# A change to a kernel

A Trainium2 kernel in Tile. Each change is traced through the code before it is run; then its result is given, and at the end why.

## The inputs

From the reference program:

~~~python
kernel_name = 'mk_conv_seq_d2_conv_nchw128_68a323'
~~~

The reference program's inputs, by name, type and shape:

~~~text
x: float32 [4, 128, 128, 128]
L0_conv_ln1_g: float32 [128]
L0_conv_ln1_b: float32 [128]
L0_conv_w_qkv: float32 [128, 384]
L0_conv_w_out: float32 [128, 128]
L0_conv_b_out: float32 [128]
L0_conv_ln2_g: float32 [128]
L0_conv_ln2_b: float32 [128]
L0_conv_w_p0: float32 [128, 256]
L0_conv_b_p0: float32 [256]
L0_conv_dw_k: float32 [256, 1, 5, 5]
L0_conv_bn_g: float32 [256]
L0_conv_bn_b: float32 [256]
L0_conv_w_p2: float32 [256, 128]
L0_conv_b_p2: float32 [128]
L1_conv_w1: float32 [128, 128, 3, 3]
L1_conv_w2: float32 [128, 128, 3, 3]
L1_conv_gamma1: float32 [128]
L1_conv_beta1: float32 [128]
L1_conv_gamma2: float32 [128]
L1_conv_beta2: float32 [128]
~~~

## The kernel

This version passes the check below. Parts that the changes do not touch are left out, as marked.

~~~python
from contextlib import ExitStack, nullcontext
import concourse.bass as bass
import concourse.tile as tile
from concourse import bass_isa, mybir
from concourse.masks import make_identity
from concourse._compat import with_exitstack
F32 = mybir.dt.float32
F8 = mybir.dt.float8e4
AF = mybir.ActivationFunctionType
ALU = mybir.AluOpType
AX = mybir.AxisListType
P = 128
HEADS = 4
HD = P // HEADS
RS = 16
STEP = RS - 2
NR = (P - RS) // STEP + 1
NT = RS * RS
RB = 4
LB = 8
NBLK = P // RB
NU2 = NBLK // 2
QW = P + 2
LN_EPS = 1e-5
BN_EPS = 1e-5
ROUND = 12582912.0
N_TAPS = 25
MAX_SCORE = 64.0
GR = 8
# ... lines 30 to 39 stand in the diff
@with_exitstack
def layers(
    ctx: ExitStack,
    tc: tile.TileContext,
    safe: bool,
    flag: bass.AP,
    x: bass.AP,
    ln1_g: bass.AP,
    ln1_b: bass.AP,
    w_qkv: bass.AP,
    w_out: bass.AP,
    b_out: bass.AP,
    ln2_g: bass.AP,
    ln2_b: bass.AP,
    w_p0: bass.AP,
    b_p0: bass.AP,
    dw_k: bass.AP,
    bn_g: bass.AP,
    bn_b: bass.AP,
    w_p2: bass.AP,
    b_p2: bass.AP,
    w1: bass.AP,
    w2: bass.AP,
    gamma1: bass.AP,
    beta1: bass.AP,
    gamma2: bass.AP,
    beta2: bass.AP,
    out: bass.AP,
):
    nc = tc.nc
    B = x.shape[0]
    PSUM = bass.MemoryType.PSUM
    tag = "s" if safe else "f"
    const = ctx.enter_context(tc.tile_pool(name=f"const_{tag}", bufs=1))
    dram = ctx.enter_context(
# ... lines 75 to 85 stand in the diff
    def vector(v, name):
        n = v.shape[0] // P
        t = vectors[:, used[0] : used[0] + n]
        used[0] += n
        nc.sync.dma_start(out=t, in_=v.rearrange("(h p) -> p h", p=P))
        return t
    nc.scalar.preload_act_table_set("natural_log_exp_and_others")
# ... lines 93 to 102 left out
    g1, b1 = vector(ln1_g, "g1"), vector(ln1_b, "b1")
# ... lines 104 to 106 left out
    g2, b2 = vector(ln2_g, "g2"), vector(ln2_b, "b2")
    wp0 = const.tile([P, 2, P], F32, name="wp0")
    nc.sync.dma_start(out=wp0, in_=w_p0.rearrange("p (h m) -> p h m", h=2))
    bp0 = vector(b_p0, "bp0")
    with (
        tc.tile_pool(name=f"prep_{tag}", bufs=1) as prep,
        tc.tile_pool(name=f"ps_p_{tag}", bufs=1, space=PSUM) as ps_p,
    ):
        center = prep.tile([P, P], F32, name="center")
        nc.vector.tensor_scalar(center, ident, -1.0 / P, None, ALU.add)
# ... lines 117 to 119 left out
        nc.tensor.matmul(pb[:, 0:1], wqkv[:, :P], b1, start=True, stop=True)
        nc.vector.tensor_copy(qb, pb[:, 0:1])
        bv = prep.tile([P, 1], F32, name="bv")
        nc.tensor.matmul(pb[:, 1:2], wqkv[:, 2 * P :], b1, start=True, stop=True)
        nc.vector.tensor_copy(bv, pb[:, 1:2])
        nc.tensor.matmul(pb[:, 2:3], wo, bv, start=True, stop=True)
        nc.vector.tensor_tensor(bo, pb[:, 2:3], bo, ALU.add)
        for h in range(2):
            nc.tensor.matmul(pb[:, 3 + h : 4 + h], wp0[:, h, :], b2, start=True, stop=True)
        nc.vector.tensor_tensor(bp0, pb[:, 3:5], bp0, ALU.add)
        nc.vector.tensor_scalar(wqkv, wqkv, g1, None, ALU.mult)
        nc.vector.tensor_scalar(wp0, wp0, g2, None, ALU.mult)
        for w in (wqkv, wp0.rearrange("p h m -> p (h m)")):
            n = w.shape[1]
            pw = ps_p.tile([P, 3 * P], F32, name="pw")
            nc.tensor.matmul(pw[:, :n], center, w, start=True, stop=True)
            nc.vector.tensor_copy(w, pw[:, :n])
    quad = const.tile([P, HEADS], F32, name="quad")
    nc.vector.tensor_reduce(quad, ident.rearrange("p (q d) -> p q d", d=32), AX.X, ALU.add)
    bands = [(b, i) for b in range(B) for i in range(NR)]
    units = [(b, 0, NG) for b in range(B - 1)] + [(B - 1, g, n) for g, n in ((0, 8), (8, 4), (12, 4))]
    sctx = ctx.enter_context(ExitStack())
# ... lines 142 to 151 stand in the diff
        )
        rp, op = pool("rp", 2), pool("op", 2)
        y2p = pool("y2p", 1)
        work, dev, xnp, xfp = pool("work", 1), pool("dev", 2), pool("xnp", 3), pool("xfp", 2)
        rowp = pool("rowp", 4, space=bass.MemoryType.DRAM)
        small = pool("small", 6)
        ps_s, ps_o, ps_m = (pool(n, k, space=PSUM) for n, k in (("ps_s", 1), ("ps_o", 1), ("ps_m", 3)))
# ... lines 159 to 247 stand in the diff
            ks = const.tile([P, 1], F32, name=f"kscale{n}")
            wq.append(q)
            kscale.append(ks)
            held = {}
            def load():
                held["w"] = scratch(9 * P)
                nc.sync.dma_start(out=held["w"], in_=w)
            def largest():
# ... lines 256 to 258 left out
                store(row[0:1, :P].rearrange("a p -> p a"), am)
            def spread():
                row = held["row"]
                held["am"] = dev.tile([P, 256], F32, name="rstd")[:, :P]
                nc.sync.dma_start(out=held["am"], in_=bass.AP(row.tensor, row.offset, [[0, P], [1, P]]))
            def scales():
                alpha = held["alpha"] = small.tile([P, 1], F32, name="alpha", bufs=2)
                nc.vector.tensor_reduce(alpha, held["am"], AX.X, ALU.max)
                nc.vector.tensor_scalar(alpha, alpha, 1e-12, None, ALU.add)
# ... lines 268 to 274 left out
            def to_int():
                nc.vector.tensor_scalar(held["w"], held["w"], ROUND, None, ALU.add)
# ... lines 277 to 283 left out
            return [load, largest, spread, clip_all, widen, to_int, to_f8]
# ... lines 285 to 291 left out
        def normalise(src, n, sel=None):
# ... lines 293 to 298 left out
                ps = ps_m.tile([P, 2, 256], F32, name="pm")
# ... lines 300 to 337 left out
            def scaled():
                xn = held.pop("xn")
                halves = [xn[:, hh * n // 2 : (hh + 1) * n // 2] for hh in range(2)]
                for hh, t in enumerate(halves):
                    by = held["all"][hh].rearrange("p q w -> p (q w)") if sel is not None else t
# ... lines 343 to 345 left out
        def store(out, in_):
            stores.append((out, in_))
        def flush(n, engine=nc.sync):
            for out, in_ in stores[:n]:
                engine.dma_start(out=out, in_=in_)
            del stores[:n]
# ... lines 352 to 385 left out
        def ln1_chunks(t, sel=None):
            chunks = []
            for at, (r, n) in enumerate(row_blocks(t)):
# ... lines 389 to 400 left out
                def project(m, hh, r=r, n=n // 2, held=held):
                    r = r + hh * n
                    pm = ps_m.tile([P, 512], F32, name="pm")
# ... lines 404 to 415 left out
        def post_begin(t):
            b, i = bands[t]
            rows = RS if i == NR - 1 else STEP
# ... lines 419 to 428 left out
        def post_chunks(t, sel=None):
            b, i = bands[t]
            chunks = []
            for at, (r, n) in enumerate(finished(t)):
# ... lines 433 to 436 left out
                def project(hh, r=r, n=n, at=at, held=held):
                    if hh == 0:
                        held["xf"] = xfp.tile([P, LB * P], F32, name="xf")
                    px = slice(hh * n // 2 * P, (hh + 1) * n // 2 * P)
                    pm = ps_m.tile([P, 512], F32, name="pm")
                    po = pm[:, : n // 2 * P]
                    product(po, wo, rows_of(ob[t], r + hh * n // 2, n // 2))
                    nc.vector.scalar_tensor_tensor(
                        held["xf"][:, px], po, bo, xr[t, at][:, px], ALU.add, ALU.add
                    )
                    if hh:
                        row = i * STEP + r
                        cut = min(n, GR - row % GR)
                        for a, z in ((0, cut), (cut, n)):
                            if z > a:
                                g, ro = divmod(row + a, GR)
                                store(
                                    xf_d[b].rearrange("p (h o g c) -> p h o g c", h=2, o=GR, c=P)[
                                        :, g // 8, ro : ro + z - a, g % 8, :
                                    ],
                                    held["xf"][:, a * P : z * P].rearrange("p (r c) -> p r c", c=P),
                                )
                def second(held=held, scaled=scaled):
                    held["xn"] = scaled()
                def p0(h, hh, r=r, n=n // 2, held=held):
                    row = i * STEP + r + hh * n
                    pm = ps_m.tile([P, 512], F32, name="pm")
# ... lines 464 to 586 stand in the diff
            def late(k):
                if k < early:
                    load(k, 2, 2, 0)
                    load(k, 1, 3, 1)
# ... lines 591 to 629 stand in the diff
            S = {}
            def begin():
                ob[t] = op.tile([P, RS, P], F32, name="ob")
            def queries(j, hs, r=0, n=RS):
                return qs[t][hs, r : r + n, j * STEP : j * STEP + RS]
            def region(src, j):
                return src[t][:, j].rearrange("p r c -> p (r c)")
            def values_in(j):
                two = range(j, min(j + 2, NR))
                pv = ps_m.tile([P, 2, 2, P], F32, name="pm")
                for m in range(len(two)):
# ... lines 641 to 645 left out
                nc.scalar.copy(v[:, : len(two)], pv[:, : len(two)])
                for m in range(len(two)):
                    S["v", j + m] = v[:, m]
            def scores(j):
                sc = [ps_s.tile([P, 2, 2, NT], F32, name=f"sc{p}") for p in range(2)]
                for kc in range(2):
                    for h in range(HEADS):
                        hs = slice(h * HD, (h + 1) * HD)
                        nc.tensor.matmul(
                            sc[h // 2][:, h % 2, kc, :].rearrange("p (r c) -> p r c", c=RS),
                            region(kr, j)[hs, kc * P : (kc + 1) * P], queries(j, hs),
# ... lines 657 to 659 left out
                for p in range(2):
                    pt = att.tile([P, 2, 2, NT], F32, name="pt")
                    nc.scalar.activation(pt, sc[p], AF.Exp)
                    S["pt", j].append(pt)
            def halves(j):
                S["sm", j] = []
                for p in range(2):
                    sm = sums.tile([P, 2, NT], F32, name=f"sm{p}")
                    pt = S["pt", j][p]
                    add = nc.vector.tensor_tensor if p else nc.gpsimd.tensor_tensor
                    add(sm, pt[:, :, 0, :], pt[:, :, 1, :], ALU.add)
                    S["sm", j].append(sm)
            def scores_safe(j):
# ... lines 673 to 677 left out
                for h in range(HEADS):
                    hs = slice(h * HD, (h + 1) * HD)
                    sc = ps_s.tile([P, 2, 2, NT], F32, name=f"sc{h % 2}")
# ... lines 681 to 706 left out
            def values(j):
                pt, v = S.pop(("pt", j)), S.pop(("v", j))
                po = ps_o.tile([P, 2, NT], F32, name="po")
                for kc in range(2):
                    for h in range(HEADS):
                        hs = slice(h * HD, (h + 1) * HD)
# ... lines 713 to 716 left out
                if not safe:
                    sm = S.pop(("sm", j))
                    for h in range(HEADS):
                        hs = slice(h * HD, (h + 1) * HD)
# ... lines 721 to 730 left out
                else:
                    rd = sums.tile([P, NT], F32, name="rd")
                    nc.vector.reciprocal(rd, po[:, 1, :])
# ... lines 734 to 737 left out
                if j:
                    seam = o[:, :, j * STEP : j * STEP + 2]
                    nc.gpsimd.tensor_tensor(seam, seam, part, ALU.add)
# ... lines 741 to 744 left out
        def beside(t, sel=None):
            one = list(early) if t else ln1_chunks(1)
            early[:] = ln1_chunks(t + 2) if t + 2 < T else []
            two = post_chunks(t - 1, sel) if t else []
            had = len(todo)
            if t >= 2:
                b, i = bands[t - 2]
                if i == NR - 1 and b < B - 1:
                    todo.extend(conv_steps(b))
                    share[0] = NR if b < B - 2 else 5
                elif b == B - 1 and i == 4:
                    todo.extend(conv_steps(B - 1))
                    share[0] = 2
                elif b == B - 1 and i == 6:
                    todo.extend(conv_steps(B))
                    share[0] = 1
            fresh = len(todo) > had
            n = len(todo) // share[0] if fresh else -(-len(todo) // max(share[0], 1))
            conv = [todo.pop(0) for _ in range(n)]
            share[0] -= 1
            a1, a2 = one if one else ([None] * 9,) * 2
            b1, b2 = two if two else ([None] * 11,) * 2
            if t == T:
                return [
                    *conv, *left, *b1[:2], *b2[:2], b1[2], b1[3], b2[2], b2[3], b1[4], b2[4], b1[5], b2[5],
                    b1[6], *b1[7:], b2[6], *b2[7:],
                ]
# ... lines 772 to 778 stand in the diff
            x2 = lambda: fetch(t, 1)
# ... lines 780 to 801 stand in the diff
                if s:
                    n = len(stores)
# ... lines 804 to 810 stand in the diff
            todo += one[n : n + 1] + two[max(n - 1, 0) : n]
        todo += band_matrices()
        share[0] = NR + 1
        for blk in row_blocks(0):
            xb[0, blk[0]] = load_rows(xp, "xt", 0, *blk)
        bng, bnb = vector(bn_g, "bng"), vector(bn_b, "bnb")
# ... lines 817 to 821 left out
        with nullcontext() if safe else tc.manual_schedule(engines=MANUAL):
            ln1_begin(0)
            sel = selector(scratch(4 * P))
            for steps in zip(*ln1_chunks(0, sel)):
                run(steps)
            last = None
            for t in range(T):
                flush(len(stores))
                scores, halves, values_in, values = attention(t)
                if t + 1 < T:
# ... lines 832 to 837 stand in the diff
                    halves(j)
                    if j == 0 and t:
                        post_begin(t - 1)
                    run(side[1])
                    if j % 2 == 0:
                        values_in(j)
# ... lines 844 to 847 left out
            assert not todo
            flush(len(stores))
            post_begin(T - 1)
            bctx.close()
            pools = [actx.enter_context(tc.tile_pool(name=f"late{n}_{tag}", bufs=n)) for n in (1, 2)]
            run(left)
            left.clear()
            flush(len(stores))
            rest = conv_rest(len(units) - 1, pools[0], pools[0], pools[1])
            run(beside(T, selector(pools[0].tile([P, 4 * P], F32, name="sel"))))
            flush(len(stores))
            rest()
    def affine(mean, var, n, gamma, beta, name):
        rs = const.tile([P, n], F32, name=f"rs{name}")
        nc.vector.tensor_scalar(rs, var, BN_EPS, None, ALU.add)
# ... lines 863 to 869 left out
    def batchnorm(st, gamma, beta, ks, times, name):
# ... lines 871 to 874 left out
        at = B * NBLK - 8
# ... lines 876 to 880 left out
        def most():
            nc.vector.bn_aggr(mv, st[:, :at, :].rearrange("p c s -> p (c s)"))
            half = at * RB * P / 2.0
# ... lines 884 to 902 left out
    with (
        nullcontext() if safe else tc.manual_schedule(engines=MANUAL),
        tc.tile_pool(name=f"bn0_{tag}", bufs=1) as bn0,
        tc.tile_pool(name=f"ps_q_{tag}", bufs=1, space=PSUM) as ps_q,
    ):
        nk = NCK * 2 * 4
# ... lines 909 to 936 left out
    if not safe:
        with (
            tc.tile_pool(name="prep2", bufs=1) as prep,
            tc.tile_pool(name="ps_p2", bufs=1, space=PSUM) as ps_p,
# ... lines 941 to 969 left out
    st1 = const.tile([P, B * NBLK, 6], F32, name="st1")
    st2 = const.tile([P, B * NBLK, 6], F32, name="st2")
# ... lines 972 to 979 left out
    U = 2 * RB * P
    units = [(b, h * GR + (k - 1) % GR) for b in range(B) for h in range(2) for k in range(GR)]
    conv_units = [(b, k) for b in range(B) for k in range(2 * GR)]
# ... lines 983 to 989 left out
    def conv3x3(pool, n, w):
        b, k = conv_units[n]
        pc = pool.tile([P, 2, RB, P], F32, name="pc")
        for h in range(2):
            for t in range(9):
                dy, dx = divmod(t, 3)
                r = first_row(k % GR + dy - 1) + k // GR * 8 + h * RB
                nc.tensor.matmul(
                    pc[:, h], w[:, t, :], q1[b][:, r : r + RB, dx : dx + P],
                    start=(t == 0), stop=(t == 8),
                )
        return pc.rearrange("p h r c -> p h (r c)")
    def stats_of(st, n, pc):
        for h in range(2):
            nc.vector.bn_stats(st[:, 2 * n + h, :], pc[:, h])
# ... lines 1005 to 1012 left out
    def gelu_stage():
        with (
            tc.tile_pool(name="ld", bufs=3) as ld,
            tc.tile_pool(name="bw", bufs=2) as bw,
            tc.tile_pool(name="ps_b", bufs=2, space=PSUM) as ps_b,
            tc.tile_pool(name="ps_c", bufs=2, space=PSUM) as ps_c,
        ):
            loaded, stores = {}, []
            def load(n):
                b, k = units[n]
                cv = ld.tile([P, 2, U], F32, name="cv")
                nc.sync.dma_start(
                    out=cv,
                    in_=cv_d[b][k // GR].rearrange("(h p) m g x -> p h (m g x)", p=P)[:, :, pixels(k % GR)],
                )
                loaded[n] = [cv]
# ... lines 1029 to 1033 left out
            def gelus(n):
                for px in (slice(0, U // 2), slice(U // 2, U)) if n == 0 else (slice(0, U),):
                    cv = loaded[n][0][:, :, px]
                    for h in range(2):
                        nc.scalar.activation(
                            cv[:, h], cv[:, h], AF.Gelu, bias=sh0[:, h : h + 1], scale=sc0[:, h : h + 1]
                        )
                    nc.scalar.activation(cv, cv, AF.Gelu)
            def second_projection(n):
                b, k = units[n]
                cv, xf = loaded.pop(n)
                pb = ps_b.tile([P, 2, RB * P], F32, name="pb")
                for m in range(2):
                    px = slice(m * RB * P, (m + 1) * RB * P)
                    for h in range(2):
                        nc.tensor.matmul(
                            pb[:, m], wp2[:, h, :], cv[:, h, px], start=(h == 0), stop=(h == 1)
                        )
                y = bw.tile([P, U], F32, name="y")
                by_phase = lambda t, e: t.rearrange("p (n e) -> p e n", e=NC)[:, 2 * e : 2 * e + 2]
                for e in range(2):
                    nc.vector.scalar_tensor_tensor(
                        by_phase(y, e), pb[:, e].rearrange("p (e n) -> p e n", e=2), bp2, by_phase(xf, e),
                        ALU.add, ALU.add,
                    )
                a = bw.tile([P, U], F32, name="a")
                nc.gpsimd.tensor_scalar(a, y, 1.0, 0.0, ALU.min, ALU.max)
                stores.append((id_d[b][:, pixels(k)], y))
                return a
            def quantise(n, a):
                b, k = units[n]
                nc.vector.tensor_scalar(a, a, 15.0, ROUND, ALU.mult, ALU.add)
                to_int(rows_in(q1[b], k), a)
            def keep(n, pc):
                b, k = conv_units[n]
                c = c1_s[:, pixels(k)] if b == B - 1 else bw.tile([P, U], F32, name="c1")
                nc.scalar.copy(c, pc.rearrange("p h n -> p (h n)"))
                if b < B - 1:
                    stores.append((c1_d[b][:, pixels(k)], c))
            for n in range(2):
                load(n)
            for n in range(2):
                load_xf(n)
# ... lines 1077 to 1083 stand in the diff
                while stores:
                    out_, in_ = stores.pop(0)
                    nc.sync.dma_start(out=out_, in_=in_)
# ... lines 1087 to 1099 stand in the diff
                nc.sync.dma_start(out=out_, in_=in_)
    def last_stages():
        with (
            tc.tile_pool(name="fp", bufs=3) as fp,
            tc.tile_pool(name="zp", bufs=4) as zp,
            tc.tile_pool(name="idp", bufs=8) as idp,
            tc.tile_pool(name="ps_d", bufs=4, space=PSUM) as ps_d,
        ):
            firsts, idt = {}, {}
            order = [
                m for k in range(NU2)
                for m in (*range((B - 1) * k, (B - 1) * (k + 1)), (B - 1) * NU2 + k)
            ]
            def load_first(n):
                b, k = units[n]
                if b == B - 1:
                    firsts[n] = c1_s[:, pixels(k)]
                else:
                    firsts[n] = fp.tile([P, U], F32, name="c1l")
                    nc.sync.dma_start(out=firsts[n], in_=c1_d[b][:, pixels(k)])
            def load_id(at):
                b, k = conv_units[order[at]]
                idt[at] = idp.tile([P, U], F32, name="idt")
                nc.sync.dma_start(out=idt[at], in_=id_d[b][:, pixels(k)])
# ... lines 1124 to 1130 stand in the diff
                    load_id(n // 4)
                if n < len(units):
                    a = firsts.pop(n)
                    parts = (slice(0, RB), slice(RB, 2 * RB)) if n == 0 else (slice(0, 2 * RB),)
# ... lines 1135 to 1144 stand in the diff
                    b, k = units[n]
                    for h in parts:
                        px = slice(h.start * P, h.stop * P)
                        nc.vector.tensor_scalar(a[:, px], a[:, px], 15.0, ROUND, ALU.min, ALU.add)
                        to_int(rows_in(q1[b], k)[:, h], a[:, px])
                if n == len(units) - 1:
                    most2()
            sc2, sh2 = rest2()
            stores = []
            for at, n in enumerate(order):
                b, k = conv_units[n]
                pc = conv3x3(ps_d, n, wq[1]).rearrange("p h n -> p (h n)") if b < B - 1 else c1_s[:, pixels(k)]
                z = zp.tile([P, U], F32, name="z")
                nc.scalar.activation(z, pc, AF.Identity, bias=sh2, scale=sc2)
                nc.vector.tensor_tensor(z, z, idt.pop(at), ALU.add)
                if at + 8 < len(order):
                    load_id(at + 8)
                nc.sync.dma_start(
                    out=out[b, :, k // GR * 64 + k % GR : k // GR * 64 + 64 : GR, :],
# ... lines 1164 to 1168 left out
def conv_seq_kernel(tc: tile.TileContext, *args: bass.AP):
    nc = tc.nc
    with tc.tile_pool(name="flag", bufs=1) as fp:
# ... lines 1172 to 1182 left out
def kernel(**inputs):
# ... lines 1184 to 1190 left out
    for name in _INS:
# ... lines 1192 to 1197 left out
        args.append(nc.dram_tensor(f"in_{name}_dram", a.shape, _mybir.dt.from_np(a.dtype), kind="ExternalInput").ap())
    args.append(nc.dram_tensor("out_0_dram", tuple(inputs["x"].shape), _mybir.dt.float32, kind="ExternalOutput").ap())
# ... lines 1200 to 1203 left out
~~~

## The check

Each version is built for the chip and then run in the instruction-level simulator with its race detector on. The run must end, and the outputs must be finite and agree with the reference within bounds. A version can fail by a data race, a semaphore race, a deadlock, NaN or inf, wrong values, a read of memory that it has not written, or a refusal by the build. The simulator fills memory that was never written with NaN and refuses most reads of bytes that still belong to an earlier tile. Tile gives a tile its slot at its first write; tiles of one tag take their slots in the order in which the code first writes them, while other ready work may be reordered; a deadlock over slots is found when the kernel is built. The race detector takes semaphore waits and drains, with what follows from them, as order. Queue order serves between TensorE's matmuls and transposes, except in the row-tile case below; on another engine it does not order a compute instruction's write after an earlier compute instruction's read, whatever the distance. It also counts as data races, when nothing orders them, two engines on one PSUM bank and 32-partition quadrant, reads included; two matmuls from different row tiles of one tiling mode into one bank and quadrant; and two Pool instructions in which different Q7 cores both read or both write the same 16 partitions, the cores being counted from each operand's start partition. A wait on an engine's compute instruction covers its earlier compute instructions. Most reads of SBUF or PSUM bytes last written under another tensor's name are refused, padding included.

## Change 1, to the kernel above

~~~diff
--- before.py
+++ after.py
@@ -30,10 +30,10 @@
 NG = P // GR
 NC = 4
 CW = P // NC
-CX = CW + 1
-KD = NC * (GR + 4)
+IW = P // 2
+KD = 2 * (GR + 4)
+NS = 16
 NCK = 8
-LAG = 4
 MANUAL = {mybir.EngineType.PE, mybir.EngineType.Activation, mybir.EngineType.DVE, mybir.EngineType.SP}
 def row_chunks(start, stop, n=RB):
     return [(r, min(n, stop - r)) for r in range(start, stop, n)]
@@ -75,11 +75,11 @@
         tc.tile_pool(name=f"dram_{tag}", bufs=1, space=bass.MemoryType.DRAM)
     )
     xf_d = [dram.tile([P, P * P], F32, name=f"xf_d{b}") for b in range(B)]
-    y2_d = [dram.tile([NC * GR, 2 * P, NG + 1, CX], F32, name=f"y2_d{b}") for b in range(B)]
+    y2_d = [dram.tile([2 * GR, 2 * P, NG + 1, IW], F32, name=f"y2_d{b}") for b in range(B)]
     cv_d = [dram.tile([2, 2 * P, 32, NG // 2, CW], F32, name=f"cv_d{b}") for b in range(B)]
-    dw_d = dram.tile([2 * NCK, KD, 2, 16 * 32], F32, name="dw_d")
-    pad_d = dram.tile([2 * GR + 3, 2 * NC + 3, 2 * P], F32, name="pad_d")
-    band_d = dram.tile([32, 2, KD, 2 * P], F32, name="band_d")
+    dw_d = dram.tile([NS, 4, 32, 4, 4 * 32], F32, name="dw_d")
+    pad_d = dram.tile([3 * GR - 1, 11, 2 * P], F32, name="pad_d")
+    band_d = dram.tile([32, 4, 32, 2 * P], F32, name="band_d")
     c1_d = [dram.tile([P, P * P], F32, name=f"c1_d{b}") for b in range(B - 1)]
     id_d = [dram.tile([P, P * P], F32, name=f"id_d{b}") for b in range(B)]
     vectors, used = const.tile([P, 24], F32, name="vectors"), [0]
@@ -142,10 +142,9 @@
     stp = sctx.enter_context(tc.tile_pool(name=f"st0_{tag}", bufs=1))
     st0 = stp.tile([P, NCK, 2, 4, len(units), 6], F32, name="st0")
     mvp = stp.tile([P, 2, NCK * 2 * 4], F32, name="mvp")
-    def chunk_stats(k):
-        flat = st0[:, k].rearrange("p a j n s -> p (a j) (n s)")
-        for m in range(8):
-            nc.vector.bn_aggr(mvp[:, :, 8 * k + m], flat[:, m, :])
+    def channel_stats(at):
+        flat = st0.rearrange("p k a j n s -> p (k a j) (n s)")
+        nc.vector.bn_aggr(mvp[:, :, at], flat[:, at, :])
     with ExitStack() as actx:
         pool = lambda name, bufs, **k: actx.enter_context(
             tc.tile_pool(name=f"{name}_{tag}", bufs=bufs, **k)
@@ -159,89 +158,87 @@
         bctx = actx.enter_context(ExitStack())
         pool = lambda name, bufs: bctx.enter_context(tc.tile_pool(name=f"{name}_{tag}", bufs=bufs))
         xp, yp, sums = pool("xp", 2), pool("yp", 2), pool("sums", 1)
-        up, cp = pool("up", 3), pool("cp", 2)
+        up, wp, cp = pool("up", 3), pool("wp", 4), pool("cp", 4)
         att, attn_t, attn_v = pool("att", 2 if safe else 4), pool("attn_t", 2), pool("attn_v", 2)
-        y2t = [[y2p.tile([P, RB, NC * CX], F32, name=f"y2_{h}{n}") for n in range(2)] for h in range(2)]
-        for t in (*y2t[0], *y2t[1]):
-            nc.gpsimd.memset(t, 0.0)
+        y2t = [[y2p.tile([P, RB, 2, IW], F32, name=f"y2_{h}{n}") for n in range(2)] for h in range(2)]
         stores = []
         xb, xr, yr, qs, kr, ob = {}, {}, {}, {}, {}, {}
         def scratch(n):
-            return up.tile([P, 4 * (NG + 1) * CX], F32, name="u")[:, :n]
+            return up.tile([P, 2 * NG * IW], F32, name="u")[:, :n]
         def band_matrices():
             held = {}
             def zeros():
-                zero = scratch(48 * CX)
+                zero = scratch(24 * IW)
                 nc.gpsimd.memset(zero, 0.0)
                 held["taps"] = taps = scratch(2 * P)[:N_TAPS]
                 nc.sync.dma_start(out=taps, in_=dw_k.rearrange("c o i j -> (o i j) c"))
-                n = (2 * GR + 3) * (2 * NC + 3) * 2 * P // P
+                n = (3 * GR - 1) * 11 * 2 * P // P
                 nc.sync.dma_start(
                     out=pad_d.rearrange("y x c -> (y x c)").rearrange("(p n) -> p n", p=P),
                     in_=zero[:, :n],
                 )
                 held["zero"] = zero
             def edges(b):
-                step = (NG + 1) * CX
-                for m, n, g in ((0, 2 * NC, 0), (2 * NC, 6 * NC, NG)):
+                step = (NG + 1) * IW
+                for m, n, g in ((0, 4, 0), (4, 2 * GR - 4, NG)):
                     n = 2 * n
                     nc.sync.dma_start(
                         out=bass.AP(
-                            y2_d[b].tensor, y2_d[b][m, 0, g, 0:1].offset, [[n * step, P], [step, n], [1, CX]]
+                            y2_d[b].tensor, y2_d[b][m, 0, g, 0:1].offset, [[n * step, P], [step, n], [1, IW]]
                         ),
-                        in_=held["zero"][:, : n * CX].rearrange("p (n x) -> p n x", x=CX),
+                        in_=held["zero"][:, : n * IW].rearrange("p (n x) -> p n x", x=IW),
                     )
             def padded_taps():
                 for dy in range(5):
                     nc.sync.dma_start(
-                        out=pad_d[GR - 1 + dy, NC - 1 : NC + 4, :],
+                        out=pad_d[GR - 1 + dy, 3:8, :],
                         in_=held["taps"][5 * dy : 5 * dy + 5, :],
                     )
-            def by_outputs(ro, a):
+            def by_outputs(ro):
                 for eo in range(NC):
                     nc.sync.dma_start(
-                        out=band_d[NC * ro + eo].rearrange("s (r a e) c -> a s r (e c)", a=2, e=2)[a],
+                        out=band_d[NC * ro + eo].rearrange("s (r e) c -> s r (e c)", e=2),
                         in_=bass.AP(
                             pad_d.tensor,
-                            pad_d[GR - 1 - ro, NC - 1 + 2 * (1 - a) - eo, 0:1].offset,
-                            [[NC * 2 * P, 2], [(2 * NC + 3) * 2 * P, GR + 4], [1, 4 * P]],
+                            pad_d[GR - 1 - ro, 3 - eo, 0:1].offset,
+                            [[2 * 2 * P, 4], [11 * 2 * P, 16], [1, 4 * P]],
                         ),
                     )
-            def load(c, s):
-                by_m = scratch(32 * 64)[:KD].rearrange("p (m c) -> p m c", m=32)
+            def load(i):
+                held[i] = by_m = scratch(32 * 64).rearrange("p (m c) -> p m c", m=32)
                 nc.sync.dma_start(
-                    out=by_m, in_=band_d[:, s, :, c : c + 64].rearrange("m p c -> p m c")
-                )
-                held[c, s] = by_m
-            def turn(c, s, half):
+                    out=by_m,
+                    in_=band_d[:, :, :, 64 * i : 64 * i + 64].rearrange("m s p c -> (s p) m c"),
+                )
+            def turn(i, half):
                 if half == 0:
-                    held["c"] = scratch(32 * 64)[:KD]
-                by_m, by_c = held[c, s], held["c"]
+                    held["c"] = scratch(32 * 64)
+                by_m, by_c = held[i], held["c"]
                 nc.vector.tensor_copy(
                     by_c[:, half * 1024 : half * 1024 + 1024].rearrange("p (c m) -> p m c", m=32),
                     by_m[:, :, 32 * half : 32 * half + 32],
                 )
                 if half:
-                    del held[c, s]
-                    nc.sync.dma_start(
-                        out=dw_d[c // 16 : (c + 64) // 16, :, s, :].rearrange("k p n -> p k n"),
-                        in_=by_c.rearrange("p (k n) -> p k n", n=16 * 32),
-                    )
+                    del held[i]
+                    for sh in range(4):
+                        nc.sync.dma_start(
+                            out=dw_d[:, i, :, sh, :].rearrange("k p n -> p k n"),
+                            in_=by_c[32 * sh : 32 * sh + 32].rearrange("p (k n) -> p k n", k=NS),
+                        )
             def several(*steps):
                 def run_all():
                     for s in steps:
                         s()
                 return run_all
             each = lambda f, args: [lambda a=a: f(*a) for a in args]
-            pieces = [(c, s) for c in range(0, 2 * P, 64) for s in range(2)]
             steps = [zeros, *each(edges, [(b,) for b in range(B)]), padded_taps, lambda: None]
-            steps += each(by_outputs, [(ro, a) for ro in range(GR) for a in range(2)])
-            steps += [lambda: None, lambda: load(*pieces[0])]
-            for n, p in enumerate(pieces):
+            steps += each(by_outputs, [(ro,) for ro in range(GR)])
+            steps += [lambda: None, lambda: load(0)]
+            for i in range(4):
                 steps.append(
-                    several(lambda p=p: turn(*p, 0), *each(load, pieces[n + 1 : n + 2]))
-                )
-                steps.append(lambda p=p: turn(*p, 1))
+                    several(lambda i=i: turn(i, 0), *each(load, [(i + 1,)] if i < 3 else []))
+                )
+                steps.append(lambda i=i: turn(i, 1))
             return steps
         def quantised(n, w):
             q = const.tile([P, 9, P], F8, name=f"wq{n}")
@@ -464,123 +461,124 @@
                     product(pm[:, : n * P], wp0[:, h, :], held["xn"][hh])
                     y = y2t[h].pop(0)
                     y2t[h].append(y)
-                    to = y[:, :n].rearrange("p r (a f x) -> p r a f x", a=2, x=CX)
-                    by = pm[:, : n * P].rearrange("p (r x a f) -> p r a f x", r=n, a=2, f=2)
                     nc.scalar.activation(
-                        to[:, :, 0, :, :CW], by[:, :, 0], AF.Identity, bias=bp0[:, h : h + 1]
-                    )
-                    nc.vector.tensor_scalar(
-                        to[:, :, 1, :, 1:], by[:, :, 1], bp0[:, h : h + 1], None, ALU.add
+                        y[:, :n],
+                        pm[:, : n * P].rearrange("p (r c e) -> p r e c", r=n, e=2),
+                        AF.Identity, bias=bp0[:, h : h + 1],
                     )
                     cut = min(n, GR - (row + 2) % GR)
                     for a, z in ((0, cut), (cut, n)):
                         if z > a:
                             g, r0 = divmod(row + 2 + a, GR)
                             store(
-                                y2_d[b][NC * r0 : NC * (r0 + z - a), h * P : (h + 1) * P, g, :].rearrange(
-                                    "q p x -> p q x"
+                                y2_d[b][2 * r0 : 2 * (r0 + z - a), h * P : (h + 1) * P, g, :].rearrange(
+                                    "m p x -> p m x"
                                 ),
-                                y[:, a:z].rearrange("p r (q x) -> p (r q) x", x=CX),
+                                y[:, a:z].rearrange("p r e x -> p (r e) x"),
                             )
                 chunks.append(
                     [lambda p=project: p(0), lambda p=project: p(1), squares, variance, deviation, spread, second]
                     + [lambda p=p0, h=h, hh=hh: p(h, hh) for hh in range(2) for h in range(2)]
                 )
             return chunks
-        def weights(wt, k, jj, n, dma):
-            for half in range(2):
-                dma(
-                    out=wt[64 * half : 64 * half + KD].rearrange("p s c m -> p s (c m)"),
-                    in_=dw_d[2 * k + half, :, :, 256 * jj : 256 * (jj + n)],
-                )
-        def depthwise(outs, wt, ut, n):
-            for j in range(n // 4):
-                for s in range(2):
-                    for half in range(2):
-                        hs = slice(64 * half, 64 * half + KD)
-                        for q in range(4):
-                            c = 4 * j + q
-                            nc.tensor.matmul(
-                                outs[half][32 * q : 32 * q + 32, j],
-                                wt[hs, s, c, :], ut[hs, c, : outs[half].shape[2], s : s + CW],
-                                start=(s == 0), stop=(s == 1),
-                            )
+        def depthwise(outs, wt, ut):
+            for s, (a, z) in ((1, (0, CW)), (0, (1, CW)), (3, (0, CW - 1)), (2, (0, CW))):
+                for i in range(4):
+                    hs = slice(32 * i, 32 * i + KD)
+                    for q in range(4):
+                        nc.tensor.matmul(
+                            outs[i][32 * q : 32 * q + 32, :, a:z],
+                            wt[hs, s, q, :], ut(q)[hs, :, 2 * a + s - 1 : 2 * z + s - 2 : 2],
+                            start=(s == 1), stop=(s == 2),
+                        )
         def fetch_input(ut, b, g, ch, below):
             n, ng = ut.shape[1:3]
-            rows = 4 if below else GR
-            for half in range(2):
-                to = ut[64 * half + NC * GR * below : 64 * half + NC * (GR * below + rows)]
-                src = y2_d[b][0 : NC * rows, ch + 16 * half : ch + 16 * half + n]
-                if ng > NG:
-                    m = (n * ng - below) * CX
+            m = 8 if below else 2 * GR
+            for i in range(4):
+                at = 32 * i + 2 * GR * below
+                c = 64 * i + ch
+                nc.sync.dma_start(
+                    out=ut[at : at + m].rearrange("p c g x -> p c (g x)"),
+                    in_=y2_d[b][:m, c : c + n, g + below : g + below + ng].rearrange("p c g x -> p c (g x)"),
+                )
+        def results(b, g, ng, i, k):
+            gh = -(-ng // 8)
+            return bass.AP(
+                cv_d[b].tensor,
+                cv_d[b][g // 8, 64 * i + 4 * k, 0, g % 8, 0:1].offset,
+                [[8 * CW, P], [2 * P * 32 * 8 * CW, gh], [1, ng // gh * CW]],
+            )
+        def stat(i, k, n):
+            return st0.rearrange("p k a j n s -> p (k a j) n s")[:, NS * i + k, n, :]
+        def conv_steps(n):
+            b, g0, ng = units[n]
+            nk = max(1, 8 // ng)
+            nu = max(1, ng // 8)
+            ahead = {16: 1, 8: 3, 4: 2}[ng]
+            steps, U, W = [], {}, {}
+            def load(at):
+                k = nk * at
+                W[at] = []
+                for m in range(nk):
+                    wt = wp.tile([P, 4, 4, 32], F32, name="w")
                     nc.sync.dma_start(
-                        out=to.rearrange("p c g x -> p (c g x)")[:, :m],
-                        in_=bass.AP(src.tensor, src.offset + below * CX, [src.ap[0], [1, m]]),
+                        out=wt.rearrange("p s c m -> p (s c m)"), in_=dw_d[k + m].rearrange("i p s n -> (i p) (s n)")
                     )
-                else:
-                    nc.sync.dma_start(
-                        out=to.rearrange("p c g x -> p c (g x)"),
-                        in_=src[:, :, g + below : g + below + ng].rearrange("p c g x -> p c (g x)"),
+                    W[at].append(wt)
+                nc_ = 4 * nk // nu
+                U[at] = []
+                for m in range(nu):
+                    ut = scratch(nc_ * ng * IW).rearrange("p (c g x) -> p c g x", c=nc_, g=ng)
+                    U[at].append(ut)
+                    for below in range(2):
+                        fetch_input(ut, b, g0, 4 * k + nc_ * m, below)
+            def products(at):
+                us, ws = U.pop(at), W.pop(at)
+                nc_ = 4 * nk // nu
+                sc = [ps_s.tile([P, 2, 2, NT], F32, name=f"sc{p}") for p in range(2)]
+                w = ng * CW
+                banks = [
+                    sc[i // 2][:, i % 2].rearrange("p a n -> p (a n)")[:, : nk * w] for i in range(4)
+                ]
+                for m in range(nk):
+                    depthwise(
+                        [t[:, m * w : (m + 1) * w].rearrange("p (g x) -> p g x", x=CW) for t in banks],
+                        ws[m],
+                        lambda q: us[(4 * m + q) // nc_][:, (4 * m + q) % nc_],
                     )
-        def conv_steps(n, ahead=2):
-            b, g0, ng = units[n]
-            nc_ = min(8, 64 // ng)
-            tiles = [(k, jj, c) for k in range(NCK) for jj in range(2) for c in range(0, 8, nc_)]
-            steps, U, W = [], {}, {}
-            nj = nc_ // 4
-            def load(at):
-                k, jj, c = tiles[at]
-                if c == 0:
-                    W[k, jj] = up.tile([P, 2, 8, 32], F32, name="w")
-                    weights(W[k, jj], k, jj, 1, nc.sync.dma_start)
-                gl = NG + 1 if ng == NG else ng
-                U[at] = ut = scratch(nc_ * gl * CX).rearrange("p (c g x) -> p c g x", c=nc_, g=gl)
-                for below in range(2):
-                    fetch_input(ut, b, g0, 32 * k + 8 * jj + c, below)
-            def products(at):
-                k, jj, c0 = tiles[at]
-                ut, wt = U.pop(at), W[k, jj]
-                pc = [ps_m.tile([P, nj, ng, CW], F32, name="pm") for _ in range(2)]
-                depthwise(pc, wt[:, :, c0:], ut, nc_)
-                for half in range(2):
-                    cv = cp.tile([P, nj, ng, CW], F32, name=f"c{half}")
-                    nc.scalar.copy(
-                        cv.rearrange("p j g x -> p (j g x)"), pc[half].rearrange("p j g x -> p (j g x)")
-                    )
-                    for j in range(nj):
-                        nc.vector.bn_stats(
-                            st0[:, k, half, 2 * jj + c0 // 4 + j, n, :], cv[:, j].rearrange("p g x -> p (g x)")
-                        )
-                        ch = 32 * k + 16 * half + 8 * jj + c0 + 4 * j
+                for i in range(4):
+                    cv = cp.tile([P, 2 * NT], F32, name="c")[:, : nk * w]
+                    (nc.vector.tensor_copy if i // 2 else nc.scalar.copy)(cv, banks[i])
+                    for m in range(nk):
+                        k = nk * at + m
+                        cm = cv[:, m * w : (m + 1) * w]
+                        nc.vector.bn_stats(stat(i, k, n), cm)
                         gh = -(-ng // 8)
-                        store(
-                            bass.AP(
-                                cv_d[b].tensor,
-                                cv_d[b][g0 // 8, ch, 0, g0 % 8, 0:1].offset,
-                                [[8 * CW, P], [2 * P * 32 * 8 * CW, gh], [1, ng // gh * CW]],
-                            ),
-                            cv[:, j].rearrange("p (h g) x -> p h (g x)", h=gh),
-                        )
+                        store(results(b, g0, ng, i, k), cm.rearrange("p (h n) -> p h n", h=gh))
             def begin():
                 for at in range(ahead):
                     load(at)
             steps.append(begin)
-            for at in range(len(tiles)):
+            for at in range(NS // nk):
                 def one(at=at):
-                    if at + ahead < len(tiles):
-                        load(at + ahead)
+                    if at not in U:
+                        load(at)
                     products(at)
+                    if at + ahead < NS // nk:
+                        later.append(lambda: load(at + ahead) if at + ahead not in U else None)
                 steps.append(one)
             return steps
         def conv_rest(n, w_t, u_t, c_t):
             b, g0, ng = units[n]
-            early = 3
+            early, nk = 2, 4
             def load(k, g, m, below):
-                fetch_input(U[k][:, :, g : g + m], b, g0 + g, 32 * k, below)
-            U = [u_t.tile([P, 16, ng, CX], F32, name=f"u{k}") for k in range(NCK)]
-            W = [w_t.tile([P, 2, 16, 32], F32, name=f"w{k}") for k in range(NCK)]
-            for k in range(NCK):
-                weights(W[k], k, 0, 2, nc.gpsimd.dma_start)
+                fetch_input(U[k][:, :, g : g + m], b, g0 + g, 4 * nk * k, below)
+            U = [u_t.tile([P, 4 * nk, ng, IW], F32, name=f"u{k}") for k in range(NS // nk)]
+            W = w_t.tile([P, NS, 4, 4, 32], F32, name="wr")
+            nc.gpsimd.dma_start(
+                out=W.rearrange("p k s c m -> p k (s c m)"),
+                in_=dw_d.rearrange("k i p s n -> (i p) k (s n)"),
+            )
             for k in range(early):
                 load(k, 0, 2, 0)
                 load(k, 0, 1, 1)
@@ -591,39 +589,44 @@
                 else:
                     load(k, 0, 4, 0)
                     load(k, 0, 4, 1)
-            def step(k):
-                sc = ps_s.tile([P, 2, 2, NT], F32, name=f"sc{k % 2}")
-                pc = [
-                    sc[:, half].rearrange("p a n -> p (a n)").rearrange("p (j g x) -> p j g x", j=4, g=ng)
-                    for half in range(2)
-                ]
-                depthwise(pc, W[k], U[k], 16)
-                for half in range(2):
-                    cv = c_t.tile([P, 4, ng, CW], F32, name=f"c{half}")
-                    nc.scalar.copy(
-                        cv.rearrange("p j g x -> p (j g x)"), pc[half].rearrange("p j g x -> p (j g x)")
+            def step(at):
+                w = ng * CW
+                if at % 2:
+                    banks = [ps_m.tile([P, 512], F32, name="pm") for _ in range(3)]
+                    banks.append(ps_o.tile([P, 2, NT], F32, name="po").rearrange("p a n -> p (a n)"))
+                else:
+                    sc = [ps_s.tile([P, 2, 2, NT], F32, name=f"sc{p}") for p in range(2)]
+                    banks = [sc[i // 2][:, i % 2].rearrange("p a n -> p (a n)") for i in range(4)]
+                for m in range(2):
+                    k = 2 * at + m
+                    depthwise(
+                        [t[:, m * w : (m + 1) * w].rearrange("p (g x) -> p g x", x=CW) for t in banks],
+                        W[:, k], lambda q: U[k // nk][:, 4 * (k % nk) + q],
                     )
-                    for j in range(4):
-                        nc.vector.bn_stats(
-                            st0[:, k, half, j, n, :], cv[:, j].rearrange("p g x -> p (g x)")
-                        )
-                    engine = (nc.sync, nc.scalar)[half]
-                    engine.dma_start(
+                for i in range(4):
+                    cv = c_t.tile([P, 2, w], F32, name=f"c{i}")
+                    (nc.vector.tensor_copy if i // 2 else nc.scalar.copy)(
+                        cv.rearrange("p m n -> p (m n)"), banks[i][:, : 2 * w]
+                    )
+                    for m in range(2):
+                        nc.vector.bn_stats(stat(i, 2 * at + m, n), cv[:, m])
+                    k = 2 * at
+                    (nc.scalar if i // 2 else nc.sync).dma_start(
                         out=bass.AP(
                             cv_d[b].tensor,
-                            cv_d[b][g0 // 8, 32 * k + 16 * half, 0, g0 % 8, 0:1].offset,
-                            [[8 * CW, P], [4 * 32 * 8 * CW, 4], [1, ng * CW]],
+                            cv_d[b][g0 // 8, 64 * i + 4 * k, 0, g0 % 8, 0:1].offset,
+                            [[8 * CW, P], [4 * 32 * 8 * CW, 2], [1, w]],
                         ),
-                        in_=cv.rearrange("p j g x -> p j (g x)"),
+                        in_=cv,
                     )
+                for i in range(4):
+                    for m in range(2):
+                        channel_stats(NS * i + 2 * at + m)
             def run_all():
-                for k in range(4):
+                for k in range(NS // nk):
                     late(k)
-                for k in range(NCK):
-                    step(k)
-                    chunk_stats(k)
-                    if k + 4 < NCK:
-                        late(k + 4)
+                for at in range(NS // 2):
+                    step(at)
             return run_all
         def attention(t):
             b, i = bands[t]
@@ -772,7 +775,7 @@
             c = [[] for _ in range(NR)]
             d = [[] for _ in range(NR)]
             twice = len(conv) > NR
-            for j in sorted((1, 3, 5, 7, 8, 4, 6, 2, 0)[: len(conv)]):
+            for j in sorted((0, 4, 8, 6, 2, 1, 5, 3, 7)[: len(conv)]):
                 c[j] = [conv.pop(0)]
                 d[j] = [conv.pop(0)] if twice and j and conv else []
             x1 = lambda: fetch(t, 0)
@@ -780,22 +783,25 @@
             f, left[:] = list(left), b2[7:]
             s1 = early[0][0] if early else None
             plan = [
-                ([a1[1]], [], f, [*c[0], a1[2]]),
+                ([a1[1]], [], [*c[0], *f], [a1[2]]),
                 ([], [a1[3], *c[1]], [], [a2[0]]),
-                ([a2[1]], [a1[4]], b1[:2], [*c[2], a2[2]]),
+                ([a2[1]], [a1[4]], [*c[2], *b1[:2]], [a2[2]]),
                 ([], [a2[3], *c[3]], [], [b1[2]]),
-                ([b1[3]], [a2[4]], [*a1[5:], *b2[:2]], [*c[4], b1[4]]),
+                ([b1[3]], [a2[4]], [*c[4], *a1[5:], *b2[:2]], [b1[4]]),
                 ([], [b1[5], *c[5]], [], [b2[2]]),
-                ([b2[3]], [b1[6]], a2[5:], [*c[6], b2[4]]),
+                ([b2[3]], [b1[6]], [*c[6], *a2[5:]], [b2[4]]),
                 ([], [b2[5], x1, *c[7]], [], []),
-                ([], [b2[6], x2], b1[7:], [*c[8], s1]),
+                ([], [b2[6], x2], [*c[8], *b1[7:]], [s1]),
             ]
             if t == 0:
                 plan[0] = ([], [], [], [*c[0], *a1[:3]])
             if t <= NR:
                 left[:] = [*b1[9:], *b2[7:]]
                 full = (f[:3], f[3:], b1[:2], a1[5:7], a1[7:], b2[:2], a2[5:7], a2[7:], b1[7:9])
-                plan = [(one, two, w, four) for (one, two, three, four), w in zip(plan, full)]
+                plan = [
+                    (one, two, [*(c[j] if j % 2 == 0 and j + t else []), *w], four)
+                    for j, ((one, two, three, four), w) in enumerate(zip(plan, full))
+                ]
             return [(one, two, three, four + d[j]) for j, (one, two, three, four) in enumerate(plan)]
         def run(steps):
             for s in steps:
@@ -804,7 +810,7 @@
                     s()
                     flush(n)
         T = len(bands)
-        todo, share, left, early = [], [0], [], []
+        todo, share, left, early, later = [], [0], [], [], []
         wq, kscale = [], []
         one, two = quantised(0, w1), quantised(1, w2)
         for n in range(len(one) + 1):
@@ -832,6 +838,8 @@
                     ln1_begin(t + 1)
                 for j, side in enumerate(beside(t)):
                     scores(j)
+                    while later:
+                        later.pop(0)()
                     if last:
                         last()
                     run(side[0])
@@ -1077,7 +1085,8 @@
             gelus(0)
             before1()
             before2()
-            for n in range(len(units) + LAG):
+            lag = 3
+            for n in range(len(units) + lag):
                 if n + 2 < len(units):
                     load(n + 2)
                     load_xf(n + 2)
@@ -1087,13 +1096,13 @@
                 if n + 1 < len(units):
                     gelus(n + 1)
                 a = second_projection(n) if n < len(units) else None
-                if n >= LAG:
-                    pc = conv3x3(ps_c, n - LAG, wq[0])
+                if n >= lag:
+                    pc = conv3x3(ps_c, n - lag, wq[0])
                 if a is not None:
                     quantise(n, a)
-                if n >= LAG:
-                    stats_of(st1, n - LAG, pc)
-                    keep(n - LAG, pc)
+                if n >= lag:
+                    stats_of(st1, n - lag, pc)
+                    keep(n - lag, pc)
                 if n == len(units) - 1:
                     most1()
             for out_, in_ in stores:
@@ -1124,7 +1133,8 @@
             for n in range(2):
                 load_first(n)
             sc1, sh1 = rest1()
-            for n in range(len(units) + LAG):
+            lag = 4
+            for n in range(len(units) + lag):
                 if n + 2 < len(units):
                     load_first(n + 2)
                 if n % 4 == 3 and n // 4 < 8:
@@ -1135,10 +1145,10 @@
                     for h in parts:
                         px = slice(h.start * P, h.stop * P)
                         nc.scalar.activation(a[:, px], a[:, px], AF.Relu, bias=sh1, scale=sc1)
-                if n >= LAG:
-                    b, k = conv_units[n - LAG]
-                    pc = conv3x3(ps_d, n - LAG, wq[1])
-                    stats_of(st2, n - LAG, pc)
+                if n >= lag:
+                    b, k = conv_units[n - lag]
+                    pc = conv3x3(ps_d, n - lag, wq[1])
+                    stats_of(st2, n - lag, pc)
                     if b == B - 1:
                         nc.scalar.copy(c1_s[:, pixels(k)], pc.rearrange("p h n -> p (h n)"))
                 if n < len(units):
~~~

### Trace

1. Hunks in order.
- Constants: `CX` and `LAG` go. `IW = 64`, `KD = 24` and `NS = 16` arrive.
- DRAM: `y2_d` becomes [16, 256, 17, 64], `dw_d` [16, 4, 32, 4, 128], `pad_d` [23, 11, 256], `band_d` [32, 4, 32, 256].
- `chunk_stats` becomes `channel_stats(at)`, one column of `mvp`.
- Pools: `wp` with 4 buffers, `cp` with 4; the `y2t` memset is removed; `scratch` is 2048 floats in `up` (3 slots).
- `band_matrices` is rewritten for four shifts.
- `p0`: one ScalarE write fills `y`. Stores go by parity.
- `depthwise`, `fetch_input`, `conv_steps` and `conv_rest` work in four row strips, with PSUM from `sc0`/`sc1` (and `pm`/`po` in the rest).
- The plan in `beside` moves even `c[j]` from the fourth list to the front of the third; a `later` list is drained after `scores(j)`.
- `lag` becomes local, 3 and 4.

2. Band constants. `by_outputs(ro)` reads from `pad_d[GR - 1 - ro, 3 - eo, 0:1]` with steps of 2 columns (4), one row (16) and 512 elements. Row maximum is 7 + 15 = 22 of 23. Column maximum is 3 + 6 + 1 = 10 of 11, minimum 0. So band[m][s][(r,e)] is pad[7-ro+r, 3-eo+2s+e], which is the tap dy = r-ro, dx = 2s+e-eo. The output pixel 4x+eo needs input 4x+eo+dx-2 = 4x+2(s-1)+e, which is column 2x+s-1 of parity e. The weights are consistent.

3. Zero fills. `n` for `pad_d` is 23*11*256/128 = 506, below the 1536 columns of `zero`. Edges: m 0..3 at g = 0 gives 4*256 rows = 128*8; m 4..15 at g = 16 gives 128*24, and 24*64 = 1536 exactly. These cover image rows -2 and -1, and from 128 on. No other part of `y2_d` is zeroed.

4. Shift slices: `2 * a + s - 1 : 2 * z + s - 2 : 2`. s=1: 0:63:2, 32 values. s=0, a=1: 1:62:2, 31. s=3, z=31: 2:63:2, 31. s=2: 1:64:2, 32. Every shape matches `outs[i][..., a:z]`. The first, s=1, covers all 32 columns with `start`, so every later add has its bits set.

5. Do row tiles share a bank? Strip i starts at partition 32i and writes `sc[i // 2][:, i % 2]`, a 2 KiB bank of its own; in odd rest steps three `pm` and one `po` serve. With nk=2 the m=1 group begins after all shifts of m=0, so its `start` clears bits of a finished group, and the Trainium skill's PSUM page says data stays. The two copy engines read separate banks. No conflict.

6. Is anything unwritten read in SBUF? `y[:, :n]` is filled for both parities before `y[:, a:z]` is stored, so the lost memset is not needed. `ut` rows 32i..32i+15 come from the main fetch and the next 8 from `below`; the matmul reads 24. `dw_d` is written for all 32 rows of each strip. Closed.

7. Slots of `up`. ng=16: nc_=2, two tiles of 2*16*64 = 2048, ahead 1; `load(1)` comes after `products(0)`. ng=8: one tile each, ahead 3. ng=4: 8*4*64 = 2048, ahead 2, with 4 weight tiles in 4 `wp` slots. `later` is drained at each `scores(j)`; conv counts stay at 9 or below per band, so one step per j. No cycle is seen.

8. Step counts. ng=16 gives 1 + 16 = 17 steps; share 9: 17//9 = 1, then 2 each; share 5: 3, 4, 4, 3, 3. Unit B-1: 8, then 9. Unit B: 1 + 8 = 9. The trip for t <= NR keeps `c[j]` for even j through `if j % 2 == 0 and j + t`. `todo` empties.

9. The moved list: does `begin` still come after the stores that it needs? It is `conv[0]`, and `sorted((0, 4, ...)[: len(conv)])` puts it at j = 0, so in `c[0]`. Old plan: third list `f`, fourth list `[*c[0], a1[2]]`. New plan: third list `[*c[0], *f]`. Now `f` is `list(left)`, which beside(t-1) set with `left[:] = ... b2[7:]`. In `post_chunks` the elements from 7 on are the four `p0` calls, and those are what writes `y2_d` (through `store`). So `f` holds the second chunk's `p0` of band t-2.

10. First trip with numbers. NR = 9; at t = 10, bands[8] is (0, 8), i == NR - 1, and `todo.extend(conv_steps(0))` is fresh, given B of 2 or more. t > NR, so the printed plan holds unreplaced. Band 8 starts at image row 8*14 = 112 and has 16 rows; the lines of `finished` are left out, but its two chunks have to reach row 127, and with `LB = 8` the second is rows 120..127. Beside(9) left `[*b1[9:], *b2[7:]]`. So at j = 0 of t = 10 `begin` runs before any `p0` of those rows.

11. What `begin` reads: `load(0)` calls `fetch_input(ut, 0, 0, ch, below)` for 64i + 0..3, with g 0..15 and m 0..15, then `below` g 1..16, m 0..7. Rows 120..127 are stored at row + 2 = 122..129: g = 15, r 2..7, and g = 16, r 0..1. Both are inside the read. Nobody has written these bytes: the edges of step 3 touch only m >= 4 at g = 16 and m < 4 at g = 0.

12. Can dependency tracking repair it? The DMA is traced at the call, and the writing `store` is appended only later in Python. Tracking then sees a read before a write and makes the store wait for the read. `run` flushes only stores that existed before. The hidden lines 844 to 847 cannot insert the `f` calls ahead of `c[0]`, since both sit in one list. A correction to the closing of step 6: SBUF bytes are written, but with data that DRAM never received.

13. The consequence: the first loads for `ut` read NaN in group 15 of four channels per strip. The same order hits unit B-1 at bands[t-2].i == 4: its g = 8 `below` rows need image rows 64 and 65, in that band's second chunk.

14. Remaining places. `stat(i, k, n)` index 16i+k equals the old 8k+4a+j ordering, since both are channel/4. Rest: `U[k]` covers channels 64i+16k..+15, `4 * (k % nk) + q` picks rightly. `lag` 3 still has the three row groups that a conv needs only if its hidden ordering holds; the lines are not printed fully.

15. Weighing. The certain fault is the conv loads traced before the last `p0` stores, on every schedule. The simulator fills unwritten DRAM with NaN, so the forecast is NaN on the way; a refusal as an unwritten read is the alternative.

Verdict before the run: it produces NaN or inf (chance of passing: 10 in 100).

### Result

The version produced NaN or inf.

~~~text
NonfiniteError: y2_d0_68 has 2560 nan elements, 7.8125%
~~~

## Trying a fix

Steps 9 to 12 found it. The first fetch holds 16*2*16*64 = 32768 elements; 2560 are 10 rows (116..125) * 2 parities * 2 channels * 64. `begin` must follow `f` and its last pending `h=1` store, since strips 2 and 3 read channels from 128.

~~~diff
--- before.py
+++ after.py
@@ -557,4 +557,5 @@
                         store(results(b, g0, ng, i, k), cm.rearrange("p (h n) -> p h n", h=gh))
             def begin():
+                flush(len(stores))
                 for at in range(ahead):
                     load(at)
@@ -784,5 +785,5 @@
             s1 = early[0][0] if early else None
             plan = [
-                ([a1[1]], [], [*c[0], *f], [a1[2]]),
+                ([a1[1]], [], [*f, *c[0]], [a1[2]]),
                 ([], [a1[3], *c[1]], [], [a2[0]]),
                 ([a2[1]], [a1[4]], [*c[2], *b1[:2]], [a2[2]]),
~~~

All `p0` calls in `f` now precede `begin`, and the added `flush` issues the last `h=1` store, which `run` alone would issue only after the loads. This serves every unit, including those begun at bands 4 and 6. The flushed stores wait only for work already traced, so no cycle is expected, and no tile is added. What remains is a fault in later stages that the NaN hid, such as slots or a race in the rest. Chance of passing: 80 in 100.

The patched version passed the check.

The pass confirms the order. The patch cures the fault, and both halves are needed by the code, though no run tested one alone. It gives up starting `begin` ahead of `f`; a continuing `c[0]`, which needs nothing from `f`, now waits behind it too. The `t <= NR` plans carry only preparation steps, so they need no mending. The count rests on 8-row chunks from the left-out `finished`; the patched version was not run on a chip.

## Why change 1 failed

Tile takes dependencies in traced order: a load traced before its store makes the store wait, never the reverse. Before the change, a unit began at an odd j or through `c[0]` in the fourth list, which likely runs after the third list's `f`. Its first loads also kept to channels below 128, so a pending `h` = 1 store did no harm. By the code, a chip would be harmed: it would convolve whatever old bytes that DRAM held.

The trace in hindsight. The forecast was right, for the right cause. Steps 9 to 12 decided it.

Step 9, "`f` holds the second chunk's `p0` of band t-2", falls short at t = 10: `f` also holds `b1[9:]`, which step 10 quotes but does not use. So step 11's missing rows, "Rows 120..127 are stored at row + 2 = 122..129", should be 116 to 127, at 118 to 129; its rows would give 1536 NaN elements, not 2560. Step 13's "group 15" should add group 14.

Step 13's second site, unit B-1, has the same order by the code, but the run reported only `y2_d0`; the patched version puts that `begin` after `f` as well.

To carry over. When a change moves a load step earlier in a hand-written plan, list which deferred producer steps, of this trip or carried over from an earlier one, now follow it, and check that each store of bytes that the load reads is traced before the load.
